# A change to a kernel

A Trainium2 kernel in raw Bass. Each change is traced through the code before it is run; then its result is given, and at the end why.

## The inputs

The reference program's inputs, by name, type and shape:

~~~text
x: float32 [32, 56, 256]
ctx_512: float32 [32, 1500, 64]
L0_attn_Wq: float32 [256, 256]
L0_attn_Wk: float32 [256, 256]
L0_attn_Wv: float32 [256, 256]
L0_attn_Wp: float32 [256, 256]
L0_xattn_Wq: float32 [2048, 256]
L0_xattn_w_kc_q: float32 [16, 128, 192]
L0_xattn_w_kc_kv: float32 [16, 128, 64]
L0_xattn_W_qr: float32 [16, 192, 64]
L0_xattn_W_kr: float32 [16, 64, 64]
L0_xattn_Wo: float32 [256, 2048]
L0_ffn_gate_w: float32 [16, 256]
L0_ffn_w1: float32 [16, 256, 176]
L0_ffn_w2: float32 [16, 176, 256]
L0_ffn_sw1: float32 [1, 256, 176]
L0_ffn_sw2: float32 [1, 176, 256]
L1_attn_ln_q_g: float32 [256]
L1_attn_ln_q_b: float32 [256]
L1_attn_Wq: float32 [256, 256]
L1_attn_bq: float32 [256]
L1_attn_ln_kv_g: float32 [256]
L1_attn_ln_kv_b: float32 [256]
L1_attn_Wkv: float32 [256, 512]
L1_attn_bkv: float32 [512]
L1_attn_ln_h_g: float32 [16]
L1_attn_ln_h_b: float32 [16]
L1_attn_Wo: float32 [256, 256]
L1_attn_bo: float32 [256]
L1_xattn_Wq: float32 [256, 256]
L1_xattn_Wkv_expand: float32 [512, 64]
L1_xattn_Wout: float32 [256, 256]
L1_ffn_Wr: float32 [256, 7]
L1_ffn_br: float32 [7]
L1_ffn_gate_bias: float32 [7]
L1_ffn_Wup: float32 [7, 256, 256]
L1_ffn_bup: float32 [7, 256]
L1_ffn_Wgate: float32 [7, 256, 256]
L1_ffn_bgate: float32 [7, 256]
L1_ffn_Wdown: float32 [7, 256, 256]
L1_ffn_bdown: float32 [7, 256]
L1_ffn_Wsu: float32 [256, 256]
L1_ffn_bsu: float32 [256]
L1_ffn_Wsg: float32 [256, 256]
L1_ffn_bsg: float32 [256]
L1_ffn_Wsd: float32 [256, 256]
L1_ffn_bsd: float32 [256]
~~~

## The kernel

This version passes the check below. Parts that the changes do not touch are left out, as marked.

~~~python
from contextlib import ExitStack
import numpy as np
import concourse.bass as bass
from concourse import mybir
ALU = mybir.AluOpType
ACT = mybir.ActivationFunctionType
F32 = mybir.dt.float32
F16 = mybir.dt.float16
BF16 = mybir.dt.bfloat16
I32 = mybir.dt.int32
AX_X = mybir.AxisListType.X
P = 128
B, T, D = 32, 56, 256
H, HD = 16, 16
NT = B // 2
HALF = 64
L, DC = 1500, 64
# ... lines 18 to 24 stand in the diff
GN = GB * T
SAFE = 1e20
QUERY_TERMS = ((0, 0), (0, 1), (1, 0))
WSCALE = 64.0
QSCALE = 64.0
# ... lines 30 to 33 left out
ROW = 2 * D + 2
def block_count(layer):
    nr = E1 if layer else E0
    return (2 * B * T + nr * (BN - 1)) // BN
# ... lines 38 to 41 left out
        self.eng, self.sem, self.at, self.n = eng, sem, 0, 0
    def __call__(self, ins):
        ins.then_inc(self.sem, 1)
        self.at = self.at + 1
# ... lines 46 to 54 left out
        for par in range(2):
# ... lines 56 to 61 left out
        steps.at = start + per * (2 * pairs - first)
    for i in range(2 * pairs, n + tail):
        body(i, i % 2)
def live(i, n=NT):
    return not isinstance(i, int) or 0 <= i < n
# ... lines 67 to 70 left out
def clear_sems(nc, k):
    k["past"].close()
    k["past"], k["held"] = k["held"], ExitStack()
# ... lines 74 to 78 left out
def setup(nc, ctx, t):
    k = {"sems": [], "used": [], "held": ExitStack(), "past": ExitStack(), "whole": ctx}
    def sb(name, shape, dt=F32):
        return ctx.enter_context(nc.sbuf_tensor(name, shape, dt))
    k["x"] = sb("x_res", [P, NT, D])
    k["id32"] = sb("id32", [P, P])
    k["id16"] = sb("id16", [P, P], F16)
    k["hmask"] = sb("hmask", [P, 8])
    k["ps"] = ctx.enter_context(nc.psum_tensor("banks", [P, 8, 512], F32))
# ... lines 88 to 99 left out
    x, id32, id16 = k["x"], k["id32"], k["id16"]
    src = t["x"].rearrange("(t two) q d -> two q t d", two=2)
    with nc.Block() as block:
# ... lines 103 to 111 left out
        def _(dve):
            nc.vector.memset(k["ps"][:], 0.0)
            dve.wait_ge(loaded_id, 16)
            nc.vector.tensor_copy(id16[:], id32[:])
# ... lines 116 to 174 left out
def row_stat_buffers(nc, ctx, name):
    def sb(n, shape):
        return ctx.enter_context(nc.sbuf_tensor(f"{name}_{n}", shape, F32))
    return {"mean": sb("mean", [P, NT]), "r": sb("r", [P, NT]), "raw": sb("raw", [P, NT, 6]),
            "mv": sb("mv", [P, NT, 2]), "var": sb("var", [P, NT]), "sd": sb("sd", [P, 3, NT])}
def row_stats(nc, ctx, name, k, double=False, load=None, zero=None, ready=None, sums=None,
              act_first=None, act_last=None, buffers=None):
    def sb(n, shape):
        return ctx.enter_context(nc.sbuf_tensor(f"{name}_{n}", shape, F32))
# ... lines 184 to 272 left out
        steps.at = start + per * (NT - 2 - first)
# ... lines 274 to 277 left out
class RotaryWeights:
    current = None
    NLOAD = 16 * (8 + 2)
    def __init__(self, nc, t, whole):
        RotaryWeights.current = self
        self.t, self.ctx = t, ExitStack()
        def sb(name, shape, dt=F32):
            return self.ctx.enter_context(nc.sbuf_tensor(f"rot_{name}", shape, dt))
# ... lines 286 to 318 left out
    def prepare(self, nc, dve, hmask, Z):
# ... lines 320 to 348 left out
        dve.sem_inc(self.made, 1)
def float_attention(nc, k, t, kind):
    rot = kind == "rot"
    with ExitStack() as ctx:
        if rot:
            ctx.push(RotaryWeights.current.ctx)
        def sb(name, shape, dt=F32):
            return ctx.enter_context(nc.sbuf_tensor(f"{kind}_{name}", shape, dt))
        def sem(name):
            return new_sem(nc, k, f"{kind}_{name}")
        x, ps, id32, hmask = k["x"], k["ps"], k["id32"], k["hmask"]
# ... lines 360 to 378 left out
        qk_made, qkT_done, km_made, qT_made, s_done = (
# ... lines 380 to 389 left out
        QKT = ps[:, 3, :].rearrange("p (c n) -> p c n", c=4)
        S = ps[:, 4:6, 0:8 * T].rearrange("p a (h t) -> p a h t", h=8)
# ... lines 392 to 420 left out
        def load_weights(sp):
# ... lines 422 to 427 left out
            rows = t["ctx"][:, 0:T, :].rearrange("(t two) q d -> two q t d", two=2)
# ... lines 429 to 447 left out
        with nc.Block() as block:
# ... lines 449 to 511 left out
            def _(act):
# ... lines 513 to 531 left out
                def keep_heads(i):
                    act.wait_ge(qkT_done, i + 1)
                    if started(i - 1):
                        act.wait_ge(s_done, i)
                    kT = QKT[:, 2:4, :].rearrange("p c (b t) -> p c b t", b=2)[:, :, :, 0:T]
# ... lines 537 to 547 left out
                def keep_yT(i):
# ... lines 549 to 551 left out
                    nc.scalar.activation(yT[:].rearrange("p c n -> p (c n)"), YT,
                                         ACT.Copy).then_inc(yT_made, 1)
                def keep_xT(i):
# ... lines 555 to 564 left out
                    else:
                        nc.scalar.activation(cT[:], CP, ACT.Copy).then_inc(xT_made, 1)
                        nc.scalar.activation(xT[:, 0].rearrange("p c n -> p (c n)"), PX,
                                             ACT.Copy).then_inc(xT_made, 1)
                def keep_eT(i):
# ... lines 570 to 572 left out
                    for g in range(2):
                        nc.scalar.activation(eT[:, 4 * g:4 * g + 4, :].rearrange("p j n -> p (j n)"),
                                             ET[:, g, :], ACT.Copy).then_inc(eT_made, 1)
                def keep_projected(i):
# ... lines 577 to 580 left out
                    nc.scalar.activation(y0[:].rearrange("p h d m -> p (h d m)"), QK,
                                         ACT.Copy).then_inc(y0_made, 1)
                def keep_values(i, s4):
                    act.wait_ge(v_done, i + 1)
                    nc.scalar.activation(
                        vv[:, s4, :, :, 0:HD].rearrange("p b j d -> p (b j) d"),
                        V.rearrange("p (n d) -> p n d", d=HD), ACT.Copy).then_inc(v_made, 1)
# ... lines 588 to 609 left out
                def causal(i, s4):
                    if live(i + 1):
# ... lines 612 to 614 left out
                        nc.scalar.activation(qk[:].rearrange("p h d -> p (h d)"), QK,
                                             ACT.Copy).then_inc(qk_made, 1)
# ... lines 617 to 631 left out
            def _(pe):
# ... lines 633 to 652 left out
                def scores(i):
# ... lines 654 to 657 left out
                    pe.sem_inc(begun, 1)
# ... lines 659 to 665 left out
                    for c in range(2):
                        for a in range(2):
                            rows = slice(a * HALF, (a + 1) * HALF)
# ... lines 669 to 674 left out
                    ins.then_inc(s_done, 1)
# ... lines 676 to 695 left out
                def values(i, s4):
                    pe.wait_ge(eT_made, 2 * (i + 1))
                    pe.wait_ge(v_made, i + 1)
                    pe.sem_inc(begun, 1)
                    for j in range(8):
                        for u in range(2):
                            rows = slice(u * HALF, (u + 1) * HALF)
# ... lines 703 to 784 left out
            def _(dve):
# ... lines 786 to 846 left out
                else:
# ... lines 848 to 852 left out
                    dve.sem_inc(m4_made, 1)
# ... lines 854 to 980 left out
def self_attention(nc, k, t, kind, prefetch=None):
# ... lines 982 to 985 left out
    with ExitStack() as ctx:
        def sb(name, shape, dt=F32):
            return ctx.enter_context(nc.sbuf_tensor(f"{kind}_{name}", shape, dt))
        def sem(name):
            return new_sem(nc, k, f"{kind}_{name}")
        latent = LatentWeights.current if prefetch else None
        x, ps, id32, id16, hmask = k["x"], k["ps"], k["id32"], k["id16"], k["hmask"]
# ... lines 993 to 1019 left out
        qk_made, v_made, qkT_done, qT_made, km_made, s_done = (
# ... lines 1021 to 1030 left out
        QKT = ps[:, 3, :].rearrange("p (c n) -> p c n", c=4)
        S2 = ps[:, 4:6, 0:8 * T]
        S = S2.rearrange("p a (h t) -> p a h t", h=8)
# ... lines 1034 to 1079 left out
        def load_weights(sp):
# ... lines 1081 to 1094 left out
            else:
# ... lines 1096 to 1100 left out
                rows = t["ctx"][:, 0:T, :].rearrange("(t two) q d -> two q t d", two=2)
# ... lines 1102 to 1156 left out
        with nc.Block() as block:
# ... lines 1158 to 1245 left out
            def _(act):
# ... lines 1247 to 1253 left out
                def keep_qk(i):
                    if live(i + 1):
                        act.wait_ge(qkT_done, i + 2)
                        if live(i):
                            act.wait_ge(s_done, i + 1)
                        kT = QKT[:, 2:4, :].rearrange("p c (b t) -> p c b t", b=2)[:, :, :, 0:T]
# ... lines 1260 to 1270 left out
                def body(i, par):
                    if causal:
                        keep_qk(i)
                    if live(i - 1) and not bit:
                        act.wait_ge(y_done, i)
                        nc.scalar.activation(yT[:].rearrange("p c n -> p (c n)"), Y,
                                             ACT.Copy).then_inc(yT_made, 1)
                    if causal and live(i + 1):
                        act.wait_ge(proj_done, i + 2)
                        nc.scalar.activation(vv[:, (par + 1) % 2, :, 0:HD],
                                             PJ[:, 512:768].rearrange("p (h d) -> p h d", h=H),
                                             ACT.Copy).then_inc(v_made, 1)
# ... lines 1283 to 1295 left out
                    if live(i + 2):
# ... lines 1297 to 1306 left out
                        else:
                            src = PX[:, 0:P].bitcast(F16) if bit else PX
                            nc.scalar.activation(xT[:, 0, :, :].rearrange("p c n -> p (c n)"), src,
                                                 ACT.Copy).then_inc(xT_made, 1)
                            if causal:
                                nc.scalar.activation(cT[:], ps[:, 3, 256:256 + P],
                                                     ACT.Copy).then_inc(xT_made, 1)
# ... lines 1314 to 1328 left out
                    if live(i - 1) and bit:
                        act.wait_ge(yT_done, i)
                        nc.scalar.activation(yT[:].rearrange("p c n -> p (c n)"), Y[:, 0:D],
                                             ACT.Copy).then_inc(yT_made, 1)
# ... lines 1333 to 1345 left out
                    if live(i - 1) and bit:
# ... lines 1347 to 1349 left out
                        nc.scalar.activation(zc[:], Z, ACT.Copy).then_inc(z_used, 1)
                    if live(i):
# ... lines 1352 to 1355 left out
                        for c in range(rounds):
                            act.wait_ge(wT_done, i * rounds + (c + 1))
                            bank = ps[:, 6 + c % 2, :]
                            bank = bank.bitcast(F16) if bit else bank
                            nc.scalar.activation(WTs[:, c * hp:(c + 1) * hp, :],
                                                 bank.rearrange("p (h n) -> p h n", h=hp),
                                                 ACT.Copy).then_inc(wTs_made, 1)
                    if causal and live(i + 2):
                        act.wait_ge(proj_done, i + 3)
                        nc.scalar.activation(qk[:].rearrange("p h d -> p (h d)"), PJ[:, 0:512],
                                             ACT.Copy).then_inc(qk_made, 1)
# ... lines 1367 to 1370 left out
            def _(pe):
# ... lines 1372 to 1383 left out
                def transposed_weights(i):
                    if live(i):
                        pe.wait_ge(w_made, i + 1)
                        pe.wait_ge(w2_made, i + 1)
                        for c in range(rounds):
                            if c >= 2:
                                pe.wait_ge(wTs_made, i * rounds + (c - 1))
                            bank = ps[:, 6 + c % 2, :]
                            bank = bank.bitcast(F16) if bit else bank
# ... lines 1393 to 1396 left out
                def scores(i):
                    if live(i + 1):
# ... lines 1399 to 1402 left out
                        pe.sem_inc(s_begun, 1)
# ... lines 1404 to 1410 left out
                        for c in range(2):
                            for a in range(2):
                                rows = slice(a * HALF, (a + 1) * HALF)
# ... lines 1414 to 1420 left out
                        ins.then_inc(s_done, 1)
# ... lines 1422 to 1521 left out
            def _(dve):
# ... lines 1523 to 1536 left out
                dve.sem_inc(m4_made, 1)
# ... lines 1538 to 1544 left out
                def center(i):
                    if bit and (not isinstance(i, int) or i >= 1):
                        dve.wait_ge(e2_made, i)
                    dve.wait_ge(s_done, i + 1)
# ... lines 1549 to 1733 left out
def general_latent_scores(nc, k, t, bad, A16, cols, cosK, sinK, CT):
    ps, id32, NQ, C3 = k["ps"], k["id32"], 2 * T, KT // 3 * KP
    with ExitStack() as ctx:
        def sb(name, shape):
            return ctx.enter_context(nc.sbuf_tensor(f"gen_{name}", shape, F32))
        def sem(name):
            return new_sem(nc, k, f"gen_{name}")
# ... lines 1741 to 1746 left out
        raw_in, kv_made, kvT_done, q_done, kvT_made = (
            sem("rows_loaded"), sem("kv_made"), sem("kvT_done"), sem("q_done"), sem("kvT_made"))
        s_done, max_made, exp_done, probs_made, pT_done, pT_made, c_done, c_made = (
# ... lines 1750 to 1752 left out
        with nc.Block() as block:
            @block.sync
            def _(sp):
                with sp.If(sp.value_load(bad[:]) != 0):
                    with sp.Fori(0, B) as b:
                        sp.wait_ge(kv_made, b + 1)
                        sp.dma_start(raw[:], t["ctx"][ds(b, 1)].rearrange(
                            "o (p t) d -> p (o t) d", t=KT)).then_inc(raw_in, 16)
            @block.tensor
            def _(pe):
                with pe.If(pe.value_load(bad[:]) != 0):
                    with pe.Fori(0, B) as b:
                        pe.wait_ge(kv_made, b + 2)
# ... lines 1766 to 1779 left out
                        for j in range(8):
# ... lines 1781 to 1786 left out
                            ins.then_inc(s_done, 1)
# ... lines 1788 to 1811 left out
            def _(dve):
                with dve.If(dve.value_load(bad[:]) != 0):
# ... lines 1814 to 1818 left out
                    dve.sem_inc(kv_made, 1)
                    with dve.Fori(0, B) as b:
# ... lines 1821 to 1827 left out
                        nc.vector.tensor_tensor(kv[:], rot1[:], rot2[:], ALU.add).then_inc(kv_made, 1)
# ... lines 1829 to 1833 left out
                        for j in range(8):
                            dve.wait_ge(s_done, b * 8 + (j + 1))
# ... lines 1836 to 1846 left out
                            nc.vector.tensor_copy(pT[:], ps[0:KP, 5:8, 0:4 * NQ]).then_inc(pT_made, 1)
# ... lines 1848 to 1854 left out
class LatentWeights:
    current = None
    def __init__(self, nc, t):
        LatentWeights.current = self
        self.ctx, self.outer, self.kept = ExitStack(), ExitStack(), ExitStack()
        def sb(name, shape, ctx=self.ctx):
            return ctx.enter_context(nc.sbuf_tensor(f"lat_{name}", shape, F32))
# ... lines 1862 to 1884 left out
    def kept_by(g):
        return 3 * g if not isinstance(g, int) or 1 <= g < H else {0: 1, H: 3 * H - 1, H + 1: 3 * H}[g]
    def products(self, nc, pe, bank, g):
        first = isinstance(g, int) and g == 0
        pe.wait_ge(*((self.loaded, 128) if first else (self.made, self.kept_by(g - 1))))
        pe.sem_inc(self.begun, 1)
        if live(g, H):
            for c in range(2):
                ins = nc.tensor.matmul(
                    bank[0:96, c * DC:(c + 1) * DC],
                    self.wqr[:, g, c * 96:(c + 1) * 96],
                    self.wkr[:, g, :], start=True, stop=True)
        if live(g - 1, H):
            for c in range(2):
                ins = nc.tensor.matmul(
                    bank[:, 2 * DC:3 * DC],
                    self.kcq[:, g - 1, c, :],
                    self.r2[:, c, :], start=c == 0, stop=c == 1)
        if live(g - 2, H):
            for c in range(2):
                ins = nc.tensor.matmul(
                    bank[:, (3 + c) * DC:(4 + c) * DC],
# ... lines 1907 to 1909 left out
    def keep(self, nc, act, bank, g):
        act.wait_ge(self.done, g + 1)
        if live(g - 2, H):
            nc.scalar.activation(
                self.A[:, :, ds(g - 2, 1), :].rearrange("p c o d -> p c (o d)"),
                bank[:, 3 * DC:5 * DC].rearrange("p (c d) -> p c d", c=2), ACT.Copy, scale=QSCALE
                ).then_inc(self.made, 1)
        if live(g - 1, H):
            nc.scalar.activation(self.g2[:], bank[:, 2 * DC:3 * DC], ACT.Copy).then_inc(self.made, 1)
        if live(g, H):
            nc.scalar.activation(self.r2[:].rearrange("p c d -> p (c d)"), bank[0:96, 0:2 * DC],
                                 ACT.Copy).then_inc(self.made, 1)
def latent_attention(nc, k, t, weights):
    with ExitStack() as ctx:
        def sb(name, shape, dt=F32, c=ctx):
            return c.enter_context(nc.sbuf_tensor(f"lat_{name}", shape, dt))
        def sem(name):
            return new_sem(nc, k, f"lat_{name}")
        x, ps, id32, id16 = k["x"], k["ps"], k["id32"], k["id16"]
# ... lines 1929 to 1949 left out
        def keep_products(act, first, last):
            for j in range(first, last):
                act.wait_ge(b_done, j + 1)
                nc.scalar.activation(Bs[:, j, :], ps[:, 6 + j % 2, 0:D], ACT.Copy).then_inc(b_made, 1)
        def act_first(act):
            act.wait_ge(weights.made, 3 * H)
            nc.scalar.activation(A16[:, 0], A[:], ACT.Copy).then_inc(ah_made, 1)
# ... lines 1957 to 1965 left out
        QT = sb("QT", [P, B, 2, 8, T], F16)
        CT = QT[:].rearrange("p b w j t -> p b (w j t)").bitcast(F32)
        cols = sb("cols", [P, 2, 2, B * T], F16)
        bad = sb("bad", [1, 1], mybir.dt.int32)
        q_done, qh_made, ql_made = sem("q_done"), sem("qh_made"), sem("ql_made")
        B16 = sb("B16", [P, 8, 2, D], F16)
        bh_made, bl_made = sem("bh_made"), sem("bl_made")
        with ExitStack() as main:
            def bank(j):
# ... lines 1975 to 1981 stand in the diff
            def tile_slot(tt, par):
                return (tt + 4 * par) % NPB
# ... lines 1984 to 1996 stand in the diff
            recs = nc.dram_tensor("lat_reciprocals", (2, 8 * T), F32, kind="Internal").ap()
            den_kept, den_in, rec_made, rec_sent, rec_in = (
                sem("den_kept"), sem("den_spread"), sem("reciprocals_made"), sem("reciprocals_sent"),
                sem("reciprocals_loaded"))
            good, all_good = sb("good", [P, 8 * T], c=main), sb("all_good", [P, 1], c=main)
            badf, good7 = sb("badf", [1, 1], c=main), sb("good7", [P, 1], c=main)
            ones = sb("ones", [KP, DC], c=main)
            xn = sb("xn", [P, 4, D], c=main)
            xn_made, xn_turned, ch_cols, cl_cols = (
                sem("rows_normalised"), sem("columns_turned"), sem("columns_high"), sem("columns_low"))
            def next_columns(g, j):
                return g * 4 + (4 + j // 2)
            def live_columns(g):
# ... lines 2010 to 2016 stand in the diff
                sem("scores_done"), sem("exp_done"), sem("pv_done"), sem("summed"))
# ... lines 2018 to 2024 stand in the diff
                @block.sync
                def _(sp):
                    def load_rows(b, par):
                        sp.dma_start(raw[:, par], t["ctx"][ds(b, 1)].rearrange(
                            "o (p t) d -> p (o t) d", t=KT)).then_inc(raw_in[par], 16)
                    def body(b, par):
                        if not live(b, B):
                            return
                        if past(b, 1) and live(b + 1, B):
                            sp.wait_ge(rotated, b)
                            load_rows(b + 1, (par + 1) % 2)
                        if past(b, 2):
                            sp.wait_ge(ql_made, QALL)
                            sp.wait_ge(s_done, (b - 1) * KT)
                        elif not past(b, 1):
                            sp.wait_ge(ql_made, 4 + 8)
                        for r in (0, DC):
                            for u in range(2):
                                sp.dma_start(
# ... lines 2044 to 2049 stand in the diff
                        sp.wait_ge(den_kept, b + 1)
                        for u in range(2):
                            sp.dma_start(den7[u * DC:(u + 1) * DC, :],
                                         den[u * DC:u * DC + 1, :].rearrange("o (p e) -> o p e", e=DR)
                                         ).then_inc(den_in, 16)
# ... lines 2055 to 2059 left out
                        if past(b, 1):
# ... lines 2061 to 2064 left out
                                         ).then_inc(rec_in, 16)
                    load_rows(0, 0)
                    load_rows(1, 1)
                    over_tiles(sp, body, 1, n=B)
                    spread_reciprocals(B - 2)
# ... lines 2070 to 2075 stand in the diff
                    nc.gpsimd.tensor_tensor(B16[:, :, 1, :], Bs[:], B16[:, :, 0, :],
                                            ALU.subtract).then_inc(bl_made, 1)
                    pool.wait_ge(tables, 32)
                    Q = DC // 2
                    def body(b, par):
                        r = raw[:, par]
                        pool.wait_ge(raw_in[par], half_count(b, par))
                        if past(b, 2):
                            pool.wait_ge(kv_made, b - 1)
                        s(nc.gpsimd.tensor_tensor(rot[:, par], r, cosK[:], ALU.mult))
                        s.settle()
# ... lines 2087 to 2089 left out
                        s(nc.gpsimd.tensor_tensor(rot2[:, :, Q:DC], r[:, :, 0:Q], sinK[:, :, Q:DC],
                                                  ALU.mult))
                        s.settle()
                        nc.gpsimd.tensor_tensor(rot[:, par], rot[:, par], rot2[:],
                                                ALU.add).then_inc(rotated, 1)
# ... lines 2095 to 2101 stand in the diff
                    over_tiles(pool, body, 0, s, 3, n=B)
                @block.tensor
                def _(pe):
                    def turn_columns(i, slot):
                        par = slot % 2
                        pe.wait_ge(xn_made, i + 1)
                        if not isinstance(i, int) or i >= 2:
# ... lines 2109 to 2113 left out
                    def queries_of(g):
                        pe.wait_ge(cl_cols, g * 4 + 4)
                        for j in range(8):
                            if j % 2 and live_columns(g):
                                turn_columns(next_columns(g, j), j // 2)
                            pe.wait_ge(ql_made, g * 8 + (1 + j))
                            for n, (w, v) in enumerate(QUERY_TERMS):
                                for c in range(2):
                                    ins = nc.tensor.matmul(
                                        ps[:, j % 4, 0:GN], A16[:, w, c, 2 * j:2 * j + 2, :].rearrange(
# ... lines 2124 to 2145 stand in the diff
                            pe.wait_ge(kv_made, b + 1)
                        if tt == 0 and past(b, 1):
                            pe.wait_ge(pv_kept, b)
                        for u in range(2):
                            ins = nc.tensor.matmul(ps[u * DC:(u + 1) * DC, 6, 0:8 * T],
                                                   kv[:, par, tt, :], Pb[:, tile_slot(tt, par), u, :],
                                                   start=tt == 0, stop=tt == KT - 1)
# ... lines 2153 to 2160 stand in the diff
                        ins.then_inc(den_done, 1)
                    def scores(b, par, pair, u):
                        n = 2 * pair + u
                        if past(b, 1) or n >= 3:
                            pe.wait_ge(exp_done, b * KT + (n - 2))
                        for m, (low, w) in enumerate(((0, 0), (0, 1), (1, 0))):
                            for q in range(2):
                                rows = slice(q * DC, (q + 1) * DC)
                                ins = nc.tensor.matmul(
                                    ps[0:KP, n % 3 * 2 + q, 0:8 * T],
                                    kT[rows, par, 2 * pair + low, 0:KP],
                                    Q2[rows, par, w, 8 * u:8 * u + 8, :].rearrange("p h t -> p (h t)"),
                                    start=m == 0, stop=m == 2)
                        ins.then_inc(s_done, 1)
                    def body(b, par):
                        if not live(b, B):
                            for i in range(4):
# ... lines 2178 to 2201 stand in the diff
                                elif past(b, 1):
                                    values(b - 1, (par + 1) % 2, KT + tt)
                            if g == 0 and past(b, 1):
                                denominators(b - 1, (par + 1) % 2)
                    over_tiles(pe, body, 1, n=B)
                    for tt in range(KT - 4, KT):
                        values(B - 1, 1, tt)
                    denominators(B - 1, 1)
                    pe.wait_ge(reduced, 1)
                    nc.tensor.matmul(ps[0:1, 0, 0:1], all_good[0:KP, :], ones[:, 0:1], start=True,
                                     stop=True).then_inc(counted, 1)
                @block.scalar
                def _(act):
                    def columns_high(i, par):
                        act.wait_ge(xn_turned, i + 1)
                        nc.scalar.activation(
                            cols[:, 0, :, ds(i * 2 * T, 2 * T)].rearrange("p c (b t) -> p c b t", b=2),
                            ps[:, 4 + par, 0:D].rearrange("p (c b t) -> p c b t", c=2, b=2)[:, :, :, 0:T],
                            ACT.Copy).then_inc(ch_cols, 1)
                    def keep_queries(g):
                        for j in range(8):
                            if j % 2 and live_columns(g):
                                columns_high(next_columns(g, j), j // 2 % 2)
# ... lines 2225 to 2243 stand in the diff
                        if past(b, 2):
                            act.wait_ge(pv_done, (b - 1) * KT)
                        nc.scalar.activation(kv[:, par], rot[:, par], ACT.Copy).then_inc(kv_made, 1)
                    def keep_context(b):
                        act.wait_ge(pv_done, (b + 1) * KT)
                        if past(b, 1):
                            act.wait_ge(ct_made, b)
                        nc.scalar.activation(pv[:], ps[:, 6, 0:8 * T], ACT.Copy).then_inc(pv_kept, 1)
                    def keep_denominators(b):
                        act.wait_ge(den_done, b + 1)
                        if past(b, 1):
                            act.wait_ge(den_in, 32 * b)
                        nc.scalar.activation(den[:], ps[:, 7, 0:8 * T], ACT.Copy).then_inc(den_kept, 1)
                    def body(b, par):
                        if not live(b, B):
                            for i in range(4):
                                columns_high(i, i % 2)
                            keep_queries(0)
                            high(0, 0)
# ... lines 2263 to 2269 stand in the diff
                            pair, u = n // 2, n % 2
                            slot = tile_slot(2 * pair, par)
                            if n == 4 and past(b, 1):
                                keep_context(b - 1)
                            act.wait_ge(s_done, b * KT + (n + 1))
                            if u == 0 and (past(b, 1) or 2 * pair >= NPB):
                                act.wait_ge(pv_done, b * KT + (2 * pair + 2 - NPB))
                                act.wait_ge(summed, b * (KT - 1) + (
                                    max(2 * pair + 1 - NPB, 1) if 2 * pair >= NPB
                                    else 2 * pair + 2 - NPB))
# ... lines 2280 to 2295 stand in the diff
                    nc.vector.memset(ones[:], 1.0).then_inc(ones_made, 1)
                    dve.sem_inc(ql_made, 4)
                    def normalise(i):
                        if i >= 4:
# ... lines 2300 to 2314 left out
                    def low_queries(g):
                        for j in range(8):
# ... lines 2317 to 2319 left out
                            nc.vector.tensor_tensor(
                                QT[:, ds(g * GB, GB), 1, j, :], bank(j), QT[:, ds(g * GB, GB), 0, j, :],
# ... lines 2322 to 2341 left out
                    def body(b, par):
                        for tt in range(1, KT):
                            dve.wait_ge(exp_done, b * KT + (tt // 2 * 2 + 2))
                            if tt == 1:
                                if past(b, 2):
# ... lines 2347 to 2350 left out
                            else:
                                dve.wait_ge(summed, b * (KT - 1) + (tt - 1))
                                ins = nc.vector.tensor_tensor(dsum[:, par], dsum[:, par],
                                                              Pb[:, tile_slot(tt, par)], ALU.add)
                            ins.then_inc(summed, 1)
                            if tt == 6 and past(b, 1):
                                reciprocals(b - 1)
                            if tt == KT - 2 and past(b, 1):
                                dve.wait_ge(pv_kept, b)
                                dve.wait_ge(rec_in, 32 * b)
                                context(b - 1, pv[:])
                    over_tiles(dve, body, 0, n=B)
                    n = (B - 1) * DR
                    rec = rec7[:].rearrange("p b e -> p (b e)")
                    dve.wait_ge(rec_made, B - 1)
# ... lines 2366 to 2371 left out
                    dve.wait_ge(ct_made, B - 1)
                    dve.wait_ge(den_done, B)
# ... lines 2374 to 2382 left out
                    dve.wait_ge(pv_done, B * KT)
                    context(B - 1, ps[:, 6, 0:8 * T])
# ... lines 2385 to 2393 left out
        with nc.Block() as block:
# ... lines 2395 to 2416 left out
            def _(act):
                def body(i, s4):
                    if live(i + 2):
                        if live(i - 2):
                            act.wait_ge(o_done, i - 1)
                        nc.scalar.activation(C16[:, (s4 + 2) % 4, 0], pair(i + 2),
                                             ACT.Copy).then_inc(ch_made, 1)
                over_quads(act, body)
            @block.vector
            def _(dve):
                def body(i, s4):
# ... lines 2428 to 2432 left out
                    if live(i):
                        dve.wait_ge(o_done, i + 1)
                        for u in range(2):
                            rows = slice(u * HALF, u * HALF + T)
# ... lines 2437 to 2453 left out
def experts(nc, k, t, layer):
# ... lines 2455 to 2464 left out
    with ExitStack() as ctx:
        def sb(name, shape, dt=F32, ctx=ctx):
            return ctx.enter_context(nc.sbuf_tensor(f"moe{layer}_{name}", shape, dt))
        kept = k["whole"] if gated else rotary.ctx
        def sem(name):
            return new_sem(nc, k, f"moe{layer}_{name}")
        x, ps, id16 = k["x"], k["ps"], k["id16"]
# ... lines 2472 to 2478 left out
        rows = arena[:, raw_words:raw_words + NT * ROW // 2].bitcast(F16).rearrange(
# ... lines 2480 to 2496 left out
        nb, cum, one = sb("nb", [P, 2, NR]), sb("cum", [P, NR]), sb("one", [P, NR])
# ... lines 2498 to 2508 left out
        if gated:
# ... lines 2510 to 2513 left out
            BK = 2 * 32 + NE
# ... lines 2515 to 2577 left out
        with nc.Block() as block:
# ... lines 2579 to 2600 left out
            def _(pool):
# ... lines 2602 to 2633 left out
                for c in range(2):
# ... lines 2635 to 2640 left out
                    for i in range(NT):
                        nc.gpsimd.indirect_dma_start(
                            xg[:, :], bass.IndirectOffsetOnAxis(ap=idx[:, c, i:i + 1], axis=0),
                            rows[:, i, :], None).then_inc((sent0, sent1)[c], 16)
# ... lines 2645 to 2652 left out
            def _(pe):
# ... lines 2654 to 2664 left out
                for i in range(NT):
# ... lines 2666 to 2668 left out
                    bank = ps[:, i % 2, 0:D].bitcast(F16)
# ... lines 2670 to 2733 left out
                def turn(b):
                    if not 0 <= b < NBLK:
                        return
                    pe.wait_ge(x_in[b % XB], 16 * (b // XB + 1))
                    if b >= 2:
                        pe.wait_ge(xT_made, b - 1)
                    bank = ps[:, 6 + b % 2, :].bitcast(F16).rearrange("p (a r) -> p a r", a=4)
                    for h in range(2):
                        for a in range(4):
                            ins = nc.tensor.transpose(bank[:, a, h * P:(h + 1) * P],
                                                      xb[:, b % XB, h, a * P:(a + 1) * P], id16[:])
                    ins.then_inc(xT_done, 1)
                def turn_weights():
                    pe.wait_ge(cwall_made, 1)
                    for r in range(2):
                        bank = ps[0:BK, 6 + r, :].bitcast(F16)
# ... lines 2750 to 2801 left out
            def _(act):
                def high(e):
                    act.wait_ge(raw_in[e % RAW], 32 * (e // RAW + 1))
                    nc.scalar.activation(w2i[:, e, 0].rearrange("p n c f -> p (n c f)"),
                                         raw[:, e % RAW, 0:NWI], ACT.Copy,
                                         scale=WSCALE).then_inc(w_high, 1)
                    nc.scalar.activation(w2d[:, e, 0].rearrange("p c d -> p (c d)"),
                                         raw[0:FP, e % RAW, NWI:], ACT.Copy,
                                         scale=WSCALE).then_inc(w_high, 1)
# ... lines 2811 to 2815 left out
                def high_rows(i):
                    if i < NT:
                        act.wait_ge(xn_made, i + 1)
                        nc.scalar.activation(rows[:, i, 0:D], xn[:, i % 4], ACT.Copy).then_inc(hi_made, 1)
                for i in range(3):
                    high_rows(i)
                for i in range(NT):
                    high_rows(i + 3)
                    if i % 2 == 0:
                        act.wait_ge(turned, i + 1)
                        nc.scalar.activation(
                            cols2[:, :, :, i * P:(i + 1) * P],
                            ps[:, i % 2, 0:D].bitcast(F16).rearrange("p (u c n) -> p u c n", u=2, c=2),
                            ACT.Copy).then_inc(copied[0], 1)
# ... lines 2830 to 2838 left out
                def units(n):
# ... lines 2840 to 2867 left out
                    nc.scalar.activation(uT2[:, n % 2, 0], uT[:, n % 2], ACT.Copy).then_inc(uh_made, 1)
# ... lines 2869 to 2879 left out
                def keep(n):
# ... lines 2881 to 2886 left out
                    nc.scalar.activation(yb[:, b % 3].rearrange("p h d -> p (h d)"),
                                         ps[:, 4 + n % 2, :], ACT.Copy).then_inc(yb_made, 1)
# ... lines 2889 to 2893 left out
                if gated:
                    nc.scalar.activation(bd16[:], bd[:], ACT.Copy, scale=WSCALE).then_inc(bd_high, 1)
# ... lines 2896 to 2919 left out
            def _(dve):
# ... lines 2921 to 2924 left out
                def low(e):
# ... lines 2926 to 3033 left out
                if gated:
# ... lines 3035 to 3060 left out
                    dve.sem_inc(cwall_made, 1)
# ... lines 3062 to 3214 left out
~~~

## The check

Each version is built for the chip and then run in the instruction-level simulator with its race detector on. The run must end, and the outputs must be finite and agree with the reference within bounds. A version can fail by a data race, a semaphore race, a deadlock, NaN or inf, wrong values, a read of memory that it has not written, or a refusal by the build. The simulator fills memory that was never written with NaN and refuses most reads of bytes that still belong to an earlier tile. The race detector takes semaphore waits and drains, with what follows from them, as order. Queue order serves between TensorE's matmuls and transposes, except in the row-tile case below; on another engine it does not order a compute instruction's write after an earlier compute instruction's read, whatever the distance. It also counts as data races, when nothing orders them, two engines on one PSUM bank and 32-partition quadrant, reads included; two matmuls from different row tiles of one tiling mode into one bank and quadrant; and two Pool instructions in which different Q7 cores both read or both write the same 16 partitions, the cores being counted from each operand's start partition. A wait on an engine's compute instruction covers its earlier compute instructions. Most reads of SBUF or PSUM bytes last written under another tensor's name are refused, padding included.

## Change 1, to the kernel above

~~~diff
--- before.py
+++ after.py
@@ -18,7 +18,7 @@
 HEPS = 1e-5
 QEPS = 1e-5
 MAGIC = 12582912.0
-KS = 126
+KS = 128
 KT, KP = 12, 125
 KD, DCQ = 128, 192
 NG, GB = 4, 8
@@ -1975,7 +1975,7 @@
                 return ps[:, j % 4, 0:GN].rearrange("p (b t) -> p b t", b=GB)
             QALL = 4 + NG * 8
             def halves(par, low):
-                return kk[:, par, low:KT:2, :]
+                return kk[0:KP, par, low:KT:2, :]
             def paired(a):
                 return a.rearrange("p (a q) d -> p a (q d)", q=2)
             NPB = 8
@@ -1984,13 +1984,14 @@
             raw = sb("raw", [KP, 2, KT, DC], c=main)
             rot, rot2 = sb("rot", [KP, 2, KT, DC], c=main), sb("rot2", [KP, KT, DC], c=main)
             kv = sb("kv", [KP, 2, KT, DC], c=main)
-            kk = sb("kk", [KP, 2, KT, 2 * DC], F16, c=main)
+            kk = sb("kk", [P, 2, KT, 2 * DC], F16, c=main)
             Q2 = sb("Q2", [P, 2, 2, H, T], F16, c=main)
             kT = sb("kT", [P, 2, KT, KS], F16, c=main)
             Pb = sb("Pb", [KP, NPB, 2, 8 * T], c=main)
             dsum = sb("dsum", [KP, 2, 2, 8 * T], c=main)
             rD, pv = sb("rD", [P, 8 * T], c=main), sb("pv", [P, 8 * T], c=main)
-            pv_kept, turn_begun = sem("context_kept"), sem("key_turns_begun")
+            pv_kept, rests_zeroed, turn_begun = (
+                sem("context_kept"), sem("row_rests_zeroed"), sem("key_turns_begun"))
             DR = 8 * T // DC
             den = sb("den", [P, 8 * T], c=main)
             den7, rec7 = sb("den7", [P, DR], c=main), sb("rec7", [P, B - 1, DR], c=main)
@@ -2010,7 +2011,7 @@
                 return not isinstance(g, int) or g + 1 < NG
             own_pool = sem("pool")
             raw_in = [sem("even_rows_loaded"), sem("odd_rows_loaded")]
-            kv_made, kT_done, kT_made = sem("kv_made"), sem("kT_done"), sem("kT_made")
+            kv_made, kT_in = sem("kv_made"), sem("keys_turned")
             rotated, kh_made, kl_made = sem("rows_rotated"), sem("kh_made"), sem("kl_made")
             spread = [sem("even_queries_spread"), sem("odd_queries_spread")]
             s_done, exp_done, pv_done, summed = (
@@ -2018,7 +2019,6 @@
             den_done, ct_made, ones_made, own, reduced, counted = (
                 sem("denominators_done"), sem("ct_made"), sem("ones_made"), sem("dve"),
                 sem("good_reduced"), sem("good_counted"))
-            NTURN = 2
             def past(i, least=0):
                 return not isinstance(i, int) or i >= least
             with nc.Block() as block:
@@ -2044,6 +2044,10 @@
                                     Q2[r:r + DC, par, :, 8 * u:8 * u + 8].rearrange("p w h t -> p w (h t)"),
                                     QT[u * DC:u * DC + DC, ds(b, 1)].rearrange(
                                         "p o w j t -> p (o w) (j t)")).then_inc(spread[par], 16)
+                        sp.wait_ge(kl_made, b + 1)
+                        sp.sem_inc(turn_begun, 1)
+                        sp.dma_start(kT[:, par], kk[:, par].rearrange("p t d -> p (t d)"),
+                                     transpose=True).then_inc(kT_in, 16)
                         if past(b, 2):
                             spread_reciprocals(b - 2)
                     def spread_reciprocals(b):
@@ -2070,6 +2074,8 @@
                 @block.gpsimd
                 def _(pool):
                     s = Steps(pool, own_pool)
+                    nc.gpsimd.memset(kk[96:P], 0.0).then_inc(rests_zeroed, 1)
+                    pool.wait_ge(rests_zeroed, 1)
                     pool.wait_ge(xn_made, 4)
                     nc.gpsimd.tensor_copy(B16[:, :, 0, :], Bs[:]).then_inc(bh_made, 1)
                     pool.wait_ge(bh_made, 1)
@@ -2095,7 +2101,7 @@
                         pool.wait_ge(rotated, b + 1)
                         pool.wait_ge(kh_made, b + 1)
                         if past(b, 2):
-                            pool.wait_ge(kT_done, (b - 1) * NTURN)
+                            pool.wait_ge(kT_in, 16 * (b - 1))
                         nc.gpsimd.tensor_tensor(halves(par, True), paired(rot[:, par]),
                                                 halves(par, False), ALU.subtract).then_inc(kl_made, 1)
                         pool.wait_ge(kl_made, b + 1)
@@ -2124,22 +2130,6 @@
                                             "p h d -> p (h d)"), cols[:, v, c, ds(g * GN, GN)],
                                         start=n + c == 0, stop=n == 2 and c == 1)
                             ins.then_inc(q_done, 1)
-                    def turn(b, par, c):
-                        pe.wait_ge(kl_made, b + 1)
-                        if c == 1:
-                            pe.wait_ge(kT_made, b * NTURN + 1)
-                        elif past(b, 2):
-                            pe.wait_ge(den_kept, b - 1)
-                        pe.sem_inc(turn_begun, 1)
-                        bank = ps[:, 7, :].bitcast(F16)
-                        for tt in range(8 * c, min(8 * c + 8, KT)):
-                            n = tt - 8 * c
-                            for q in range(2):
-                                rows = slice(q * DC, (q + 1) * DC)
-                                ins = nc.tensor.transpose(
-                                    bank[rows, n * KS:n * KS + KP],
-                                    kk[:, par, tt, rows], id16[0:KP, 0:KP])
-                        ins.then_inc(kT_done, 1)
                     def values(b, par, tt):
                         pe.wait_ge(exp_done, b * KT + (tt // 2 * 2 + 2))
                         if tt == 0:
@@ -2153,8 +2143,8 @@
                         ins.then_inc(pv_done, 1)
                     def denominators(b, par):
                         pe.wait_ge(summed, (b + 1) * (KT - 1))
-                        pe.wait_ge(kT_made, min(b + 1, B - 1) * NTURN + 2 if isinstance(b, int)
-                                   else b * NTURN + (NTURN + 2))
+                        if past(b, 1):
+                            pe.wait_ge(den_kept, b)
                         for u in range(2):
                             ins = nc.tensor.matmul(ps[u * DC:(u + 1) * DC, 7, 0:8 * T], ones[:],
                                                    dsum[:, par, u, :], start=True, stop=True)
@@ -2178,24 +2168,17 @@
                                 turn_columns(i, i)
                             with pe.Fori(0, NG - 1) as g:
                                 queries_of(g)
-                            turn(0, 0, 0)
                             queries_of(NG - 1)
                             pe.wait_ge(ql_made, QALL)
                             pe.wait_ge(ones_made, 1)
                             return
                         for g in range(3):
                             if g == 0:
-                                pe.wait_ge(kT_made, b * NTURN + 1)
+                                pe.wait_ge(kT_in, 16 * b + 16)
                                 pe.wait_ge(spread[par], 4 * half_count(b, par))
-                            if g == 2:
-                                pe.wait_ge(kT_made, b * NTURN + 2)
                             for pair in (2 * g, 2 * g + 1):
                                 for u in range(2):
                                     scores(b, par, pair, u)
-                            if g == 0:
-                                turn(b, par, 1)
-                            if g == 2 and live(b + 1, B):
-                                turn(b + 1, (par + 1) % 2, 0)
                             for tt in range(4 * g - 4, 4 * g):
                                 if g:
                                     values(b, par, tt)
@@ -2225,19 +2208,10 @@
                             act.wait_ge(q_done, g * 8 + (j + 1))
                             nc.scalar.activation(QT[:, ds(g * GB, GB), 0, j, :], bank(j),
                                                  ACT.Copy).then_inc(qh_made, 1)
-                    def evacuate(b, par, c):
-                        n = min(8, KT - 8 * c)
-                        act.wait_ge(kT_done, b * NTURN + (c + 1))
-                        if c == 0 and past(b, 2):
-                            act.wait_ge(s_done, (b - 1) * KT)
-                        nc.scalar.activation(
-                            kT[:, par, 8 * c:8 * c + n, 0:KP],
-                            ps[:, 7, :].bitcast(F16)[:, 0:n * KS].rearrange(
-                                "p (n k) -> p n k", n=n)[:, :, 0:KP], ACT.Copy).then_inc(kT_made, 1)
                     def high(b, par):
                         act.wait_ge(rotated, b + 1)
                         if past(b, 2):
-                            act.wait_ge(kT_done, (b - 1) * NTURN)
+                            act.wait_ge(kT_in, 16 * (b - 1))
                         nc.scalar.activation(halves(par, False), paired(rot[:, par]),
                                              ACT.Copy).then_inc(kh_made, 1)
                     def rows(b, par):
@@ -2263,7 +2237,6 @@
                             rows(0, 0)
                             with act.Fori(1, NG - 1) as g:
                                 keep_queries(g)
-                            evacuate(0, 0, 0)
                             keep_queries(NG - 1)
                             return
                         for n in range(KT):
@@ -2280,16 +2253,12 @@
                             nc.scalar.activation(Pb[:, slot:slot + 2, u, :],
                                                  ps[0:KP, n % 3 * 2:n % 3 * 2 + 2, 0:8 * T],
                                                  ACT.Exp, scale=1.0 / QSCALE).then_inc(exp_done, 1)
-                            if n == 3:
-                                evacuate(b, par, 1)
-                                if live(b + 1, B):
-                                    high(b + 1, (par + 1) % 2)
+                            if n == 3 and live(b + 1, B):
+                                high(b + 1, (par + 1) % 2)
                             if n == 7 and live(b + 1, B):
                                 rows(b + 1, (par + 1) % 2)
                             if n == 4 and past(b, 1):
                                 keep_denominators(b - 1)
-                            if n == 10 and live(b + 1, B):
-                                evacuate(b + 1, (par + 1) % 2, 0)
                     over_tiles(act, body, 1, n=B)
                 @block.vector
                 def _(dve):
~~~

### Trace

1. Hunks in order.
- `KS` 126 to 128: the last dim of `kT`.
- `halves`: now `kk[0:KP, ...]`, since `kk` has 128 partitions.
- Buffers: `kk` becomes `[P, 2, KT, 128]` F16. `kT` grows by 2·12·2·2 = 96 bytes per partition. New semaphore `rests_zeroed`.
- Semaphores: `kT_done` and `kT_made` go, `kT_in` comes; the total is unchanged. `NTURN` goes.
- SP: per b, waits `kl_made` b+1, increments `turn_begun`, issues a transposing DMA `kk[:, par]` to `kT[:, par]`, `kT_in` +16.
- Pool: memset of `kk[96:P]` with a wait; the low half waits `kT_in` 16(b-1).
- PE: `turn` removed; `denominators` waits `den_kept` b; scores wait `kT_in` 16b+16.
- ACT: `evacuate` removed; `high` waits `kT_in` 16(b-1).

2. Layout of the transpose. The input is `[128, 1536]` with column t·128+c; the output is `[128, 12, 128]`. Blocked by 128 columns, the result is `kT[c, t, p] = kk[p, t, c]`. The removed `turn` put `kk[:, par, tt, rows]` transposed at `bank[rows, n*KS...]`, thus the same `kT[c, tt, key]`. Scores read `kT[rows, par, 2*pair+low, 0:KP]`, so columns 125..127 are transposed but not used. The Trainium skill does not say how the 3-D output is numbered; the blocked reading is the one that fits a 128-partition destination.

3. Legality of that DMA. The Trainium skill's DMA page asks for HWDGE, an SBUF destination, 2-byte elements, partitions a multiple of 16, 32-byte alignment and no accumulate. It is issued from SP, F16, with 128 partitions (125 would have failed). The par stride is 12·128·2 = 3072 bytes, a multiple of 32. Base addresses are not printed. The page also warns of two transposing streams; only SP transposes in the printed code, and the indirect DMAs of `experts` carry no transpose.

4. Are all bytes of `kk` written before the first transpose? Partitions 0..124: ACT writes even t by `halves(par, False)`, Pool odd t by `halves(par, True)`; together t = 0..11, both pars. Partitions 125..127: the memset over 96..127, both pars. All are under the name `kk`. The NaN question closes.

5. The memset beside its neighbours. Its start partition is 96, so its cores are counted from there, while the later Pool writes of `kk[0:125]` start at 0: different cores write partitions 96..111. `pool.wait_ge(rests_zeroed, 1)` stands between. ACT's first `high(0, 0)` writes 96..124 after `rotated` 1, which Pool increments after that wait. `high(1)` and Pool's low halves come later still.

6. Does the transpose see both halves? SP waits `kl_made` b+1. Pool waited `kh_made` b+1 before the subtract, so ACT's half is included and the memset too.

7. Reuse of `kk`. For b=2, `high(2)` writes par 0 after `kT_in` ≥ 16, thus after transpose 0. Pool's low half waits the same. For b=31 both wait 480, transposes 0..29. b=0 and 1 use fresh slots.

8. Reuse of `kT`. Transpose 2 overwrites par 0, read by scores(0). SP's body 2 has already passed `sp.wait_ge(s_done, (b - 1) * KT)` = 12, all of scores(0). For b=31 it is 360, scores through b=29. That replaces the wait lost with `evacuate`.

9. One semaphore, several DMAs: can transpose b+1 be in flight while `kT_in` still climbs for b? The DMA page warns that two DMAs sharing a semaphore can meet a wait early. Transpose b+1 needs `kl_made` b+2, hence `kh_made` b+2, hence `high(b+1)`, which ACT issues in body b at n == 3 after `s_done` b·12+4. Those scores came after `kT_in` 16b+16. So transpose b has fully landed; for b=0, `high(1)` follows `s_done` 4, behind `kT_in` 16. At most one is in flight, and every wait is met by definite increments.

10. Deadlock at the start. SP body 0: `ql_made` 12, four spreads, then `kl_made` 1. ACT's prologue runs `keep_queries(0)`, `high(0, 0)`, `rows(0, 0)`; Pool needs `raw_in`, issued before SP's loop. Transpose 0 lands, and PE body 0 passes `kT_in` 16 and `spread[0]`. SP body 1 waits `rotated` 1, loads rows 2, spreads, waits `kl_made` 2, which needs `high(1)` at ACT body 0 n=3, which needs scores 0..3 of b=0. PE gives those in g=0 before any value product.

11. Middle trip, b=10. SP body 10 waits `kl_made` 11, so ACT body 9 n=3. That needs scores(9), thus transpose 9 from SP body 9, ahead of `spread_reciprocals(7)`. ACT body 9 n=2 waits `summed` 9·11-4 = 95, which is tt=7 of DVE body 8, beyond `reciprocals(7)`. The den7 load for 7 is in SP body 9, earlier than the new wait in body 10. Next, `spread_reciprocals(8)` in body 10 needs `den_kept` 9, at ACT body 9 n=4, one step after the n=3 that frees SP. No cycle appears. The lines of `reciprocals` and of the send part are left out.

12. Last trip. SP body 31 loads no rows; `kl_made` 32 comes from `high(31)` in ACT body 30. `kT_in` ends at 512, waited by PE body 31. Then `spread_reciprocals(30)` needs `den_kept` 31, ACT body 31 n=4, which needs `denominators(30)` in PE body 31, g=0. Closed.

13. PSUM bank 7 now belongs to `denominators`. Its call for b≥1 overwrites what ACT copied as den of b-1; `den_kept` b covers it. In the tail, `denominators(31)` waits 31, kept in ACT body 31. The first call waits `summed` 11, behind `exp_done`, behind ACT's earlier `Bs` copies out of banks 6 and 7.

14. Removed waits on PE: `kT_made` also proved ACT progress. Scores(0) n=0,1 use banks 0..3, freed by `ql_made` QALL. n=2 uses banks 4 and 5, where `turn_columns` wrote; `cl_cols` 16 in `queries_of(3)` covers their readers. Later n wait `exp_done`. Values wait `kv_made` and `pv_kept` themselves. The two row tiles q=0,1 write different banks.

15. Removed waits on ACT: `kT_done` before `high` is replaced by `kT_in`; `rows` has its own `pv_done` wait. The reuse of `rot` stays under `kv_made` b-1 and Pool's own `kl_made` wait.

16. Weighing. No race, cycle or unwritten byte was found. The riskiest new access is the transposing DMA on the shared `kT_in`; the chain through `if n == 3 and live(b + 1, B): high(...)` and `pe.wait_ge(kT_in, 16 * b + 16)` closes it, with `s_done` closing the overwrite of `kT`. What remains open is the builder's reading of the 3-D output. The forecast is a pass.

Verdict before the run: it passes the check (chance of passing: 77 in 100).

### Result

The version passed the check. It also gave the right result on a Trainium2 chip.

## Why change 1 passed

A near version failed with a data race:

~~~text
RaceCondition: Serialization hazard (Pool instruction with Q7 core 6 writing SBUF partitions 96-111 then Pool instruction with Q7 core 0 writing SBUF partitions 96-111): the earlier instruction is Pool instruction #94 and engine Pool is only synchronized with Pool instructions through #93 when the current instruction issues; two Q7 cores both reading, or both writing, the same 16 SBUF partitions at the same time can corrupt data and hang the Pool engine (seen on trn2 hardware). Make the Pool engine wait for the earlier instruction's completion before it issues the current one.
Earlier instruction:
[cut]
~~~

From that version to this one:

~~~diff
--- before.py
+++ after.py
@@ -2075,4 +2075,6 @@
                 def _(pool):
                     s = Steps(pool, own_pool)
+                    nc.gpsimd.memset(kk[96:P], 0.0).then_inc(rests_zeroed, 1)
+                    pool.wait_ge(rests_zeroed, 1)
                     pool.wait_ge(xn_made, 4)
                     nc.gpsimd.tensor_copy(B16[:, :, 0, :], Bs[:]).then_inc(bh_made, 1)
@@ -2080,7 +2082,5 @@
                     nc.gpsimd.tensor_tensor(B16[:, :, 1, :], Bs[:], B16[:, :, 0, :],
                                             ALU.subtract).then_inc(bl_made, 1)
-                    nc.gpsimd.memset(kk[96:P], 0.0).then_inc(rests_zeroed, 1)
                     pool.wait_ge(tables, 32)
-                    pool.wait_ge(rests_zeroed, 1)
                     Q = DC // 2
                     def body(b, par):
~~~

The change adds a Pool write that starts at partition 96: `nc.gpsimd.memset(kk[96:P], 0.0)`. Cores are counted from an operand's start partition, so core 0 of the memset writes partitions 96-111. In a Pool write that starts at 0, such as those to `B16`, core 6 writes them. The rule that decides the case is in the check and the message: two Pool instructions in which different cores write the same 16 partitions need a wait or an explicit drain, or what follows from them, between them, even when the tensors differ. The Trainium skill's GPSIMD page agrees that queue order is no barrier between cores.

Here the memset is the first Pool instruction printed in its block. `pool.wait_ge(rests_zeroed, 1)` stands directly after it, before the `B16` copy.

The near version placed the memset after the `B16[:, :, 1, :]` subtract. Its only Pool wait up to that point on a Pool result was `bh_made`, which covers the copy. The message fits: core 6 first, then core 0, with Pool synchronized through #93 and not #94. Likely #93 is the copy, #94 the subtract and the later instruction the memset. The wait on `rests_zeroed` came after the memset, so it ordered only what followed.

The order against Pool work of the preceding block rests on lines left out.

The trace in hindsight. The forecast was right. Step 5 decided the Pool hazard: it counts cores from start 96 and quotes the wait that closes it. It considers only the later writes of `kk`, and not the nearest neighbour, the `B16` copy, which the same wait covers. It does not ask what Pool ran before the memset, where the near version broke.

Recounted: 480 and 360 for b=31, `summed` 95 at tt=7, `kT_in` 512.

Step 2's blocked reading of the transposed output was a guess; the right values, in the simulator and on the chip, settle it. Step 11's reciprocal lines, and step 14's `turn_columns` writes and the increments of `cl_cols` rest on left-out lines; the ACT read of banks 4 and 5 is printed in `columns_high`.

To carry over. When a Pool instruction is added whose operand starts at a partition other than its neighbours', check for a completion wait or an explicit drain, or what follows from them, on both sides of it, against the Pool instruction before as well as the one after, even where the tensors differ.
